# A change to a kernel

A Trainium2 kernel in raw Bass. Each change is traced through the code before it is run; then its result is given, and at the end why.

## The inputs

The reference program's inputs, by name, type and shape:

~~~text
x: float32 [2500, 256]
src: int32 [42500]
dst: int32 [42500]
edge_attr_256: float32 [42500, 256]
edge_attr_64: float32 [42500, 64]
edge_type_8: int32 [42500]
L0_gnn_W1: float32 [8, 256, 256]
L0_gnn_self_w1: float32 [256, 256]
L0_gnn_b1: float32 [256]
L0_gnn_W2: float32 [8, 256, 256]
L0_gnn_self_w2: float32 [256, 256]
L0_gnn_b2: float32 [256]
L1_gnn_W_edge: float32 [64, 64]
L1_gnn_W_n2m: float32 [128, 256]
L1_gnn_Wq: float32 [128, 128]
L1_gnn_bq: float32 [128]
L1_gnn_Wk: float32 [128, 128]
L1_gnn_bk: float32 [128]
L1_gnn_Wv: float32 [128, 128]
L1_gnn_bv: float32 [128]
L1_gnn_We: float32 [128, 64]
L1_gnn_Wskip: float32 [128, 128]
L1_gnn_bskip: float32 [128]
L1_gnn_Wbeta: float32 [1, 384]
L1_gnn_W_m2n: float32 [256, 128]
L2_gnn_W_l1: float32 [256, 256]
L2_gnn_b1: float32 [256]
L2_gnn_W_r1: float32 [256, 256]
L2_gnn_W_l2: float32 [256, 256]
L2_gnn_b2: float32 [256]
L2_gnn_W_r2: float32 [256, 256]
L3_gnn_W1: float32 [256, 256]
L3_gnn_b1: float32 [256]
L3_gnn_W2: float32 [256, 256]
L3_gnn_b2: float32 [256]
~~~

## The kernel

This version passes the check below. Parts that the changes do not touch are left out, as marked.

~~~python
import math
import concourse.bass as bass
from concourse import mybir
from contextlib import ExitStack
F32 = mybir.dt.float32
BF16 = mybir.dt.bfloat16
I32 = mybir.dt.int32
U16 = mybir.dt.uint16
ALU = mybir.AluOpType
ACT = mybir.ActivationFunctionType
AX = mybir.AxisListType
P = 128
N = 2500
E = 42500
D = 256
REL = 8
DM = 128
DR = 64
HEADS = 4
HC = DM // HEADS
NB = -(-N // P)
LAST = N - (NB - 1) * P
NPAD = NB * P
TILES = -(-E // P)
EP = TILES * P
COLS = TILES
CH = 3
TQ = TILES // CH
RING = 16
PAIRS = -(-TILES // 2)
PSLOTS = PAIRS + NB - 1
PRING = 8
# ... lines 33 to 35 left out
GT = P // HEADS
TGROUPS = -(-TILES // GT)
# ... lines 38 to 56 left out
WM = DM + HEADS
WC = D + 1
# ... lines 59 to 64 left out
        self.i, self.step, self.k = i, step, k
# ... lines 66 to 79 left out
def pipeline(eng, count, step, stages, beside=()):
    first, last = max(lead for lead, _ in stages), min(lead for lead, _ in stages)
# ... lines 82 to 86 left out
        for lead, body in stages:
# ... lines 88 to 97 left out
        for lead, body in stages:
# ... lines 99 to 102 left out
        self.eng, self.sem, self.count, self.loop = eng, sem, 0, None
# ... lines 104 to 109 left out
    def step(self, ins):
        ins.then_inc(self.sem, 1)
        self.count += 1
    def link(self, ins):
        self.step(ins)
        self.after()
# ... lines 116 to 122 left out
def build(nc, a, out):
    top = ExitStack()
    def sb(name, shape, dt=F32, ctx=top):
        return ctx.enter_context(nc.sbuf_tensor(name, shape, dt))
    def sem(name):
        return top.enter_context(nc.semaphore(name))
# ... lines 129 to 133 left out
    sums = sb("sums", [P, 2, NB, WC])
    acc, esum = sums[:, 0, :, 0:D], sums[:, 1, :, 0:D]
    degree = sb("degree", [P, NB])
    ring = sb("ring", [P, 2 * PRING, WC])
    tile_index = sb("tile_index", [P, 2, TILES], I32)
    pair_needed = sb("pair_needed", [1, PSLOTS], I32)
    pair_blocks = sb("pair_blocks", [1, PSLOTS], I32)
# ... lines 141 to 151 left out
    onehot = sb("onehot", [P, RING, P])
# ... lines 153 to 156 left out
    ps = top.enter_context(nc.psum_tensor("ps", [P, 8, 512], F32))
# ... lines 158 to 167 left out
    chain = Chain(nc.vector, sem("vector_chain"))
# ... lines 169 to 172 left out
    BANKS = 3
# ... lines 174 to 176 left out
        array, at = spare
# ... lines 178 to 192 left out
            loaded, filled, iotas = (sem(f"in_{n}") for n in ("loaded", "filled", "iotas"))
# ... lines 194 to 196 left out
                def _(sp):
                    sp.dma_start(rec_p[:, :, :].rearrange("p t c -> p (t c)"),
                                 a["records"][0:EP, :].rearrange("(p t) c -> p (t c)", p=P)).then_inc(loaded, 16)
                    sp.dma_start(first_next[:, :], a["records"][COLS:EP + 1:COLS, :]).then_inc(loaded, 16)
                    sp.dma_start(rt[:, :, :, :].rearrange("q c p f -> q c (p f)"),
                                 a["records"][0:EP, :].rearrange("(c q p) f -> q c (p f)", c=CH, q=TQ)).then_inc(rt_loaded, 16)
                @block.gpsimd
                def _(pool):
                    pool.memset(x[:, NB - 1, :], 0.0).then_inc(x_cleared, 1)
                    pool.memset(ones[:, :], 1.0).then_inc(filled, 1)
                    pool.memset(ident[:, :], 1.0).then_inc(filled, 1)
                    pool.wait_ge(filled, 2)
                    pool.affine_select(out=ident[:, :], in_=ident[:, :], pattern=[[1, P]], compare_op=ALU.is_equal,
                                       fill=0.0, base=0, channel_multiplier=-1).then_inc(filled, 1)
                    pool.iota(iota[:, :], [[1, P]], 0, 0, allow_small_or_imprecise_dtypes=True).then_inc(iotas, 1)
                    pool.iota(iota_s[:, :], [[1, ASLOTS]], 0, 0, allow_small_or_imprecise_dtypes=True).then_inc(iotas, 1)
                    pool.iota(iota_t[:, :], [[TQ, CH]], 0, 1, allow_small_or_imprecise_dtypes=True).then_inc(iotas, 1)
                @block.tensor
                def _(pe):
                    pe.wait_ge(filled, 3)
                    pe.wait_ge(counted, 1)
                    pe.matmul(ps[:, 0, 0:1], ones[:, :], count[:, :], start=True, stop=True).then_inc(total, 1)
                @block.vector
                def _(v):
                    c = chain
                    v.wait_ge(filled, 3)
                    v.wait_ge(loaded, 32)
                    c.step(v.tensor_copy(block_f[:, 0:COLS], rec_p[:, :, 0]))
                    c.link(v.tensor_copy(block_f[:, COLS:], first_next[:, 0:1]))
                    c.link(v.tensor_tensor(breaks[:, :], block_f[:, 0:COLS], block_f[:, 1:], ALU.is_gt))
                    v.tensor_reduce(count[:, :], breaks[:, :], AX.X, ALU.add).then_inc(counted, 1)
                    v.wait_ge(total, 1)
                    c.step(v.tensor_scalar(unsorted[:, :], ps[0:1, 0, 0:1], 1.0, None, ALU.min))
# ... lines 230 to 300 left out
                def _(pe):
                    flag = is_unsorted(pe)
                    with pe.If(flag > 0):
                        pe.wait_ge(tri_ready, 1)
                        pe.wait_ge(totals_ready, 1)
                        for k, (b0, b1) in enumerate(bucket_chunks):
                            if k >= 4:
                                pe.wait_ge(prefix_taken, k - 3)
                            pe.matmul(ps[:, 2 * (k % 4), 0:b1 - b0], tri[:, :], tot[:, b0:b1], start=True, stop=True)
                            pe.matmul(ps[:, 2 * (k % 4) + 1, 0:b1 - b0], ones[:, :], tot[:, b0:b1], start=True, stop=True).then_inc(prefix_ready, 1)
# ... lines 311 to 345 left out
    def make_slots():
        with ExitStack() as ctx:
            spare_h, spare_s, spare_sums, spare_more = [h, 0], [s, 0], [sums[:, 0, :, :], 0], [sums[:, 1, :, :], 0]
            first = sb("first", [TQ, 2, CH], I32, ctx)
# ... lines 350 to 373 left out
            loaded, table_ready, product_ready = (sem(f"slots_{n}") for n in ("loaded", "table", "product"))
            PAIR_BEGUN, FIELDS, PAIR_PICK, A_BEGUN, A_PICK, UPTO = range(1, 7)
            PAIRS_OF, ENDPOINTS, TURNED, PAIR_PICKED, A_TILES, A_PICKED, ENDS = 1, 2, 4, 5, 6, 7, 8
            with nc.Block() as block:
# ... lines 378 to 429 left out
                def _(v):
# ... lines 431 to 492 left out
                    v.tensor_reduce(upto[:, 1:2], a_before[:, :], AX.X, ALU.add).then_inc(table_ready, 1)
# ... lines 494 to 529 left out
    stats = sb("stats", [P, NB, 6])
    x_measured, measured_tiles = sem("x_measured"), [0]
# ... lines 532 to 550 stand in the diff
                        c.step(v.bn_aggr(mv[:, b, :], stats[:, b, :]))
                    c.after()
                    v.tensor_scalar(small[:, 0, :], mv[:, :, 1], EPS, None, ALU.add).then_inc(var_ready, 1)
                    v.wait_ge(std_ready, nth)
                    c.link(v.reciprocal(small[:, 2, :], small[:, 1, :]))
# ... lines 556 to 563 stand in the diff
                        act.wait_ge(scale_ready, nth)
                        for b in range(NB):
# ... lines 566 to 585 stand in the diff
            g, n = t // 2, before * TILES + t
            if t % 2 == 0 and g >= PRING:
                pool.wait_ge(pair_freed, before * (PAIRS - PRING) + g - PRING + 1)
            if n >= GSEMS:
                pool.wait_ge(tile_got[n % GSEMS], n // GSEMS * 16)
            pool.indirect_dma_start(ring[:, t % (2 * PRING), 0:table.shape[1]], None, table,
                                    bass.IndirectOffsetOnAxis(ap=tile_index[:, column, t:t + 1], axis=0)).then_inc(tile_got[n % GSEMS], 16)
    def pace_pairs(sp, load=None, loaded=None, used=None, ahead=AHEAD):
        before = passes[0]
# ... lines 595 to 615 left out
    def make_slot_onehot(v, s):
        v.tensor_tensor(onehot[:, 2 * s % RING:2 * s % RING + 2, :], iota[:, :].unsqueeze(1).to_broadcast([P, 2, P]),
                        pair_local[:, s, :].unsqueeze(2).to_broadcast([P, 2, P]), ALU.is_equal).then_inc(slot_hot, 1)
    def slot_needs(pe, s):
        return pe.value_load(pair_needed[0:1, s:s + 1], min_val=1, max_val=PAIRS)
    def sum_slot(pe, s, needed, width=D, more=None):
        before, base = passes[0], passes[0] * PSLOTS
        place = (needed - 1) & (PRING - 1)
        pe.wait_ge(slot_hot, base + s + 1)
        if base + s >= BANKS:
            pe.wait_ge(slot_added, base + s + 1 - BANKS)
        pe.wait_ge(pair_landed, needed + before * PAIRS)
        for j in range(2):
            at = bass.ds(place * 2 + j, 1)
            ins = pe.matmul(ps[:, s % BANKS, 0:width], onehot[:, 2 * s % RING + j, :],
                            ring[:, at, 0:width].rearrange("p o c -> p (o c)"), start=j == 0, stop=j == 1)
        if more is not None:
            for j in range(2):
                at = bass.ds(place * 2 + j, 1)
# ... lines 635 to 637 left out
    def slot_block_of(v, s):
        return bass.ds(v.value_load(pair_blocks[0:1, s:s + 1], min_val=0, max_val=NB - 1), 1)
    def add_slot(v, with_edges, width, s, block):
# ... lines 641 to 644 left out
        if with_edges:
            target = sums[:, :, block, 0:D].rearrange("p a o c -> p (a o) c")
            product = ps[:, s % BANKS, 0:2 * D].rearrange("p (a c) -> p a c", a=2)
        else:
            target = sums[:, 0, block, 0:width].rearrange("p o c -> p (o c)")
            product = ps[:, s % BANKS, 0:width]
# ... lines 651 to 710 left out
    weights_loaded = sem("weights_loaded")
    calls = {"weights": 0, "tile": 0, "store": 0, **{k: 0 for k in range(6)}}
# ... lines 713 to 721 left out
        weights = [sb(f"beside{tiles}_w{q}", [P, 2, D], F32, ctx) for q in range(each)]
# ... lines 723 to 725 left out
        work = {"pe": [], "dve": []}
# ... lines 727 to 746 left out
                nc.tensor.wait_ge(weights_loaded, calls["weights"])
# ... lines 748 to 758 left out
        for q, (first, _, take, write) in enumerate(products):
# ... lines 760 to 763 left out
    def pair_of_rows(source, g, columns):
        rows_of = source[2 * g * P:min(2 * g + 2, TILES) * P, columns]
# ... lines 766 to 773 left out
        for tick, body in work:
# ... lines 775 to 780 left out
    def gather_sum_with_edges(table, column, products=()):
        with ExitStack() as ctx:
            load, pe_work, v_work = node_products(ctx, products)
            features = sb("features", [P, 2 * PRING, D], F32, ctx)
            with nc.Block() as block:
                @block.sync
                def _(sp):
                    load(sp)
                    def pace(source):
                        def load_features(g):
                            j = 2 * g % (2 * PRING)
                            n = min(2 * g + 2, TILES) - 2 * g
                            sp.dma_start(features[:, j:j + n, :], pair_of_rows(source, g, slice(DR, DR + D))).then_inc(edge_in[g % PRING], 16)
                        def features_loaded(g):
                            sp.wait_ge(edge_in[g % PRING], edge_count(g))
                        pace_pairs(sp, load_features, features_loaded)
                    from_sorted(sp, pace)
                @block.gpsimd
                def _(pool):
                    gather_rows(pool, table, column)
                @block.tensor
                def _(pe):
                    needed = slot_needs(pe, 0)
                    for s in range(PSLOTS):
                        sum_slot(pe, s, needed, more=features)
                        if s + 1 < PSLOTS:
                            needed = slot_needs(pe, s + 1)
                        for k in counted_at(s):
                            count_edges(pe, k)
                        beside_slot(pe_work, s)
                @block.scalar
                def _(act):
                    make_code_steps(act, counted_at(0))
                    make_code_steps(act, counted_at(1))
                    for s in range(PSLOTS):
                        make_code_steps(act, counted_at(s + 2))
                        for k in counted_at(s - 2):
                            store_counts(act, k)
                    for s in (PSLOTS - 2, PSLOTS - 1):
                        for k in counted_at(s):
                            store_counts(act, k)
                    counts_stored(act)
                @block.vector
                def _(v):
                    v.wait_ge(breaks_stored, 128)
                    chain.link(v.memset(sums[:, :, :, 0:D], 0.0))
                    sum_slots(v, D, with_edges=True, work=v_work)
        passes[0] += 1
        edge_passes[0] += 1
    def gather_sum(table, column):
        with nc.Block() as block:
            @block.sync
            def _(sp):
                load_weights(sp, w_rel, a["l0_w2"])
                pace_pairs(sp)
            @block.gpsimd
            def _(pool):
                gather_rows(pool, table, column)
            @block.tensor
            def _(pe):
                needed = slot_needs(pe, 0)
                for s in range(PSLOTS):
                    sum_slot(pe, s, needed, WC)
                    if s + 1 < PSLOTS:
                        needed = slot_needs(pe, s + 1)
                    for k in counted_at(s):
                        count_edges(pe, k)
            @block.scalar
            def _(act):
                make_code_steps(act, counted_at(0))
                make_code_steps(act, counted_at(1))
                for s in range(PSLOTS):
                    make_code_steps(act, counted_at(s + 2))
                    for k in counted_at(s - 2):
                        store_counts(act, k)
                for s in (PSLOTS - 2, PSLOTS - 1):
                    for k in counted_at(s):
                        store_counts(act, k)
            @block.vector
            def _(v):
                chain.step(v.memset(ring[:, :, D:WC], 1.0))
                chain.step(v.memset(counts[:, ARING - 1, :], 0.0))
                chain.link(v.memset(sums[:, 0, :, :], 0.0))
                sum_slots(v, WC)
        passes[0] += 1
    def attention(w_e):
        before = passes[0]
        (apart_ready, hot_ready, turned, turned_copied, attrs_picked, attrs_turned, attrs_copied, queried, projected, kve_ready, prod_ready,
         score_ready, collected, scores_turned, scores_copied, walls_loaded, heads_ready) = (
            sem(f"att_{n}") for n in ("apart", "hot", "turned", "turned_copied", "attrs_picked", "attrs_turned", "attrs_copied", "queried",
                                      "projected", "kve", "prod", "score", "collected", "scores_turned", "scores_copied",
                                      "walls", "heads"))
        (ends_ready, ends_turned, carries_ready, carries_turned, delta_ready, delta_turned, p_ready, p_copied, weighed, b_apart,
         b_hot_even, b_hot_odd, b_product, b_added) = (
            sem(f"att_{n}") for n in ("ends", "ends_turned", "carries", "carries_turned", "delta", "delta_turned", "p", "p_copied",
# ... lines 876 to 882 stand in the diff
        with ExitStack() as ctx:
            radial = sb("radial", [P, 2 * PRING, DR], F32, ctx)
# ... lines 885 to 888 left out
            kve = sb("kve", [P, 2 * SPILL, 2, 2, DM], F32, ctx)
            prod = sb("prod", [P, 2, 2 * DM], F32, ctx)
            score = sb("score", [P, 4, 2, HEADS], F32, ctx)
# ... lines 892 to 898 stand in the diff
            weights = scratch(spare_h, P, TGROUPS * GT // 2, 2, HEADS)
# ... lines 900 to 908 left out
            with nc.Block() as block:
                @block.sync
                def _(sp):
                    load_weights(sp, w_sum[0], a["l3_w1_t"])
                    load_weights(sp, w_sum[1], a["l3_w2_t"])
                    def pace(source):
                        def load_attrs(g):
                            j = 2 * g % (2 * PRING)
                            n = min(2 * g + 2, TILES) - 2 * g
                            sp.dma_start(radial[:, j:j + n, :], pair_of_rows(source, g, slice(0, DR))).then_inc(edge_in[g % PRING], 16)
                        def attrs_loaded(g):
                            sp.wait_ge(edge_in[g % PRING], edge_count(g))
# ... lines 921 to 923 left out
                def _(pool):
                    gather_rows(pool, kv_table, 1)
                @block.tensor
                def _(pe):
# ... lines 928 to 949 left out
                    def project_attrs(s):
# ... lines 951 to 953 left out
                        pe.matmul(ps[:, 4 + s % 2, 0:2 * DM], attr_t[:, s % 2, :], w_e[:, :], start=True, stop=True).then_inc(projected, 1)
# ... lines 955 to 983 left out
                    at = slot_block_of(pe, 1)
                    for k in range(PSLOTS):
# ... lines 986 to 991 left out
                        if k + 2 < PSLOTS:
                            at = slot_block_of(pe, k + 2)
# ... lines 994 to 1004 left out
                def _(act):
# ... lines 1006 to 1015 left out
                    def make_onehot(s):
# ... lines 1017 to 1019 left out
                        act.activation(onehot[:, 2 * s % RING:2 * s % RING + 2, :].rearrange("p j e -> p (j e)"), apart[:, s % 2, :], ACT.Relu,
                                       bias=ones[:, 0:1], scale=-1.0).then_inc(hot_ready, 1)
# ... lines 1022 to 1026 left out
                    def pick_attrs(s):
                        needed = act.value_load(pair_needed[0:1, s:s + 1], min_val=1, max_val=PAIRS)
# ... lines 1029 to 1041 left out
                    def spill(n):
                        first, last = n * SPILL, min((n + 1) * SPILL, PSLOTS)
                        act.wait_ge(kve_ready, last)
                        at = n % 2 * SPILL
# ... lines 1046 to 1078 left out
                def _(v):
# ... lines 1080 to 1092 left out
                    def multiply(s):
# ... lines 1094 to 1097 left out
                        v.tensor_tensor(prod[:, s % 2, :].rearrange("p (j c) -> p j c", j=2), kve[:, s % (2 * SPILL), :, 0, :],
                                        ps[:, 6 + s % 2, 0:2 * DM].rearrange("p (j c) -> p j c", j=2), ALU.mult).then_inc(prod_ready, 1)
                    def reduce(s):
# ... lines 1101 to 1103 left out
                        v.tensor_reduce(score[:, s % 4, :, :].rearrange("p j h -> p (j h)"), prod[:, s % 2, :].rearrange("p (a c) -> p a c", c=HC),
                                        AX.X, ALU.add).then_inc(score_ready, 1)
                    def collect(s, needed):
# ... lines 1107 to 1109 left out
                        at = weights[:, bass.ds(needed - 1, 1), :, :].rearrange("p o j h -> p (o j h)")
                        v.tensor_tensor(at, at, score[:, s % 4, :, :].rearrange("p j h -> p (j h)"), ALU.add).then_inc(collected, 1)
                    def tile_peaks(g):
                        if g == 0:
                            v.wait_ge(walls_loaded, 16 * 4 * HEADS)
# ... lines 1115 to 1120 left out
                    def use_sums(j):
                        v.wait_ge(sum_product, j + 1)
                        rows_of = esum[:, j // 2, :]
                        if j % 2 == 0:
                            chain.link(v.tensor_tensor(rows_of, ps[:, 3, D:2 * D], bias["l3_b1"], ALU.add))
                            v.scalar_tensor_tensor(rows_of, rows_of, SLOPE, rows_of, ALU.mult, ALU.max).then_inc(sum_used, 1)
                        else:
                            v.tensor_tensor(rows_of, ps[:, 3, D:2 * D], bias["l3_b2"], ALU.add).then_inc(sum_used, 1)
                    needed = {0: slot_needs(v, 0)}
# ... lines 1130 to 1152 left out
            with nc.Block() as block:
                @block.sync
                def _(sp):
                    for j in range(2):
# ... lines 1157 to 1165 stand in the diff
                    for k in range(0, PSLOTS, 2):
                        if k >= PRING:
                            pool.wait_ge(b_product, k - PRING + 1)
                        for j in range(2):
                            ins = pool.tensor_scalar(onehot[:, 2 * k % RING + j, :], iota[:, :], pair_local[:, k, j:j + 1], None, ALU.is_equal)
                        ins.then_inc(b_hot_even, 1)
                @block.tensor
                def _(pe):
# ... lines 1174 to 1180 left out
                    for g in range(TGROUPS):
                        pe.wait_ge(delta_ready, g + 1)
                        if g >= 4:
                            pe.wait_ge(p_ready, g - 3)
# ... lines 1185 to 1196 stand in the diff
                    def measure_apart_again(k):
                        if k >= 4:
                            act.wait_ge(b_hot_odd, k // 2 - 1)
                        for j in range(2):
                            act.activation(apart[:, k // 2 % 2, j * P:(j + 1) * P], iota[:, :], ACT.Square, bias=pair_local[:, k, j:j + 1],
                                           scale=-1.0).then_inc(b_apart, 1)
                    def make_onehot_again(k):
                        act.wait_ge(b_apart, k + 1)
                        if k >= PRING:
                            act.wait_ge(b_product, k - PRING + 1)
# ... lines 1207 to 1216 stand in the diff
                    make_onehot_again(3)
                    measure_apart_again(5)
# ... lines 1219 to 1231 left out
                def _(v):
                    c = chain
                    for k, e in enumerate((0, P - 1)):
                        v.tensor_tensor(ends[:, k, :, :], peak[:, :, e:e + 1].to_broadcast([P, TGROUPS, GT]),
                                        tile_of[:, :].unsqueeze(1).to_broadcast([P, TGROUPS, GT]), ALU.mult).then_inc(ends_ready, 1)
# ... lines 1237 to 1253 left out
                            c.step(v.scalar_tensor_tensor(peak[:, g, :], walls[:, 2 + k, g, :], carry[:, k, g:g + 1], peak[:, g, :], ALU.add, ALU.max))
                        c.after()
# ... lines 1256 to 1281 stand in the diff
        chunk_base = [calls[k] for k in range(len(outs))]
        calls["tile"] += NB
        for k in range(len(outs)):
            calls[k] += NB
# ... lines 1286 to 1293 left out
        with ExitStack() as ctx:
# ... lines 1295 to 1297 left out
            with nc.Block() as block:
                @block.sync
                def _(sp):
# ... lines 1301 to 1304 left out
                    if store is not None:
# ... lines 1306 to 1308 left out
                        with sp.Fori(0, NB // 2) as i:
                            for j in range(2):
# ... lines 1311 to 1314 left out
                                sp.dma_start(store[bass.ds(i * (2 * P) + j * P, P), :], stage[:, j, 0:store.shape[1]]).then_inc(stage_free[j], 16)
# ... lines 1316 to 1319 left out
                    def _(pool):
                        meanwhile(pool)
                def evacuate(eng, mine):
                    def body(t):
                        for k, (cols, engine, write, staged_out) in enumerate(outs):
                            if engine == mine:
                                eng.wait_ge(multiplied[k], chunk_done(k, t))
                                if staged_out:
                                    eng.wait_ge(stage_free[t.of(2)], (t.turn + stores) * 16 + 16)
                                write(eng, t, ps[:, bank(k, t), 0:cols]).then_inc(taken[k], 1)
                    return body
                @block.scalar
                def _(act):
                    if tiles == 0:
                        act.sem_inc(turned_in, 2)
                    def take_in(t):
                        act.wait_ge(turned_in, tiles + t.plus(1).n)
                        c = 0
                        for take, wide in inputs:
                            ins = take(act, dyn(t), tin[:, t.of(2), c:c + wide])
                            c += wide
                        ins.then_inc(tin_ready, 1)
                    pipeline(act, NB, 2, [(1, take_in), (0, evacuate(act, "act"))])
# ... lines 1343 to 1378 left out
    def load_count_chunk(sp, n, first=0, last=PERCHUNK):
        if n >= 2:
            sp.wait_ge(converted, (n - 1) * NB)
        for w in range(first, last):
            k = n % CHUNKS * PERCHUNK + w
            at = bass.ds(sp.value_load(window_slot[0:1, k:k + 1]), 1)
# ... lines 1385 to 1387 left out
    def average(layer, source, w_mean, write_mean, w_product, write_product, meanwhile=None, measure=False):
# ... lines 1389 to 1393 left out
        with ExitStack() as ctx:
# ... lines 1395 to 1402 left out
            with nc.Block() as block:
                @block.sync
                def _(sp):
                    load_weights(sp, w_self, w_product)
                    load_weights(sp, w, w_mean)
                    for n in range(2, CHUNKS + 1) if layer == 0 else range(CHUNKS + 1, 2 * CHUNKS):
                        load_count_chunk(sp, n)
                if meanwhile is not None:
                    @block.gpsimd
                    def _(pool):
                        meanwhile(pool)
# ... lines 1414 to 1433 left out
                def _(pe):
# ... lines 1435 to 1448 left out
                    def multiply(j):
                        pe.wait_ge(weights_loaded, weights0 + 32)
# ... lines 1451 to 1478 left out
                def _(v):
                    def widen(i):
# ... lines 1481 to 1487 left out
                        v.tensor_tensor(wide[:, i % 4, :].rearrange("p (w d) -> p w d", d=AW), upto[:, :, :, b], below[:, :, :, b],
                                        ALU.subtract).then_inc(converted, 1)
# ... lines 1490 to 1492 left out
                    def use_mean(b):
                        v.wait_ge(meant, block0 + b + 1)
                        v.wait_ge(self_used, product0 + b + 1)
                        write_mean(v, b, ps[:, 6 + b % 2, 0:D]).then_inc(mean_used, 1)
# ... lines 1497 to 1502 stand in the diff
                        c, b = i // NB, i % NB
# ... lines 1504 to 1519 left out
        return act.activation(dest, flat(acc, b), ACT.Copy, scale=small[:, 1, b])
    def copy_to_stage(c0):
        def write(eng, t, psum):
# ... lines 1523 to 1525 left out
    def add_to(dest, other, c0=0):
        def write(eng, t, psum):
            n = psum.shape[1]
            d = dest[:, dyn(t), c0:c0 + n].rearrange("p o c -> p (o c)")
            return eng.tensor_tensor(d, psum, d if other is None else other[:, 0:n], ALU.add)
        return write
    def add_to_stage(other):
# ... lines 1533 to 1540 stand in the diff
    stage = ring[:, :, :].rearrange("p r c -> p (r c)")[:, 0:RING * D].rearrange("p (j n) -> p j n", j=2)
    rows_written, row_stores = sem("rows_written"), [0]
    def store_rows(table, array):
        row_stores[0] += 1
        with nc.Block() as block:
            @block.sync
            def _(sp):
                sp.dma_start(rows(table), array[:, :, 0:D]).then_inc(rows_written, 16)
                sp.wait_ge(rows_written, 16 * row_stores[0])
# ... lines 1550 to 1553 left out
    def into(dest, other):
        return lambda v, b, psum: v.tensor_tensor(flat(dest, b), psum, flat(dest, b) if other is None else other, ALU.add)
    pool_added, pool_adds = sem("pool_added"), [0]
    def add_bias_to_x(name):
        def work(pool):
            pool_adds[0] += 1
# ... lines 1560 to 1565 stand in the diff
    low_hot = sb("low_hot", [P, 4, P], BF16, counting)
    counts = sb("counts", [P, ARING, ASTEP], U16, counting)
# ... lines 1568 to 1576 left out
    layernorm("norm0", write=False, outputs=store_walls)
    relational(0, lambda act, b, dest: normalised(act, dest, b), table0,
               self_out=[(D, "dve", add_to(s, bias["l0_b1"]), False)])
# ... lines 1580 to 1595 stand in the diff
    w_e = sb("w_e", [P, 2 * DM], F32, edge_weights)
    att = ExitStack()
    w_n2m = sb("w_n2m", [P, 1, D], F32, att)
    w_cat = sb("w_cat", [P, 1, 4 * DM], F32, att)
    def load_att_weights(sp):
        load_weights(sp, w_n2m, a["w_n2m"])
        load_weights(sp, w_cat, a["w_qskv_t"])
        calls["weights"] += 48
# ... lines 1604 to 1632 stand in the diff
    attention(w_e)
    edge_weights.close()
    dense = ExitStack()
    count_in = sb("count_in", [P, 2, PERCHUNK, ASTEP], U16, dense)
    w_out = sb("w_out", [P, 1, D], F32, dense)
    counts_loaded = [sem(f"dense_loaded{j}") for j in range(2)]
# ... lines 1639 to 1647 stand in the diff
                sp.dma_start(wbeta[:, :], a["wbeta"].to_broadcast([P, 3 * DM])).then_inc(loaded, 16)
                load_weights(sp, w_out, a["w_m2n_t"])
                load_count_chunk(sp, 0)
            @block.scalar
# ... lines 1652 to 1657 stand in the diff
                o, diff, xr = h[:, :, 0:DM], h[:, :, DM:D], s[:, :, DM:D]
# ... lines 1659 to 1678 stand in the diff
    project("att_out", [(plain(h), DM)], None, D, [(D, "dve", add_to(x, None), False)], weights=w_out, measure=True,
            issue=lambda sp: load_count_chunk(sp, 1, 0, PERCHUNK * 5 // 8))
# ... lines 1681 to 1687 stand in the diff
    def relu_mean_to_s(v, b, psum):
        chain.link(v.scalar_tensor_tensor(s[:, b, :], psum, small[:, 1, b:b + 1], s[:, b, :], ALU.mult, ALU.add))
        return v.tensor_scalar(s[:, b, :], s[:, b, :], 0.0, None, ALU.max)
    def self_to_x(v, b, psum):
# ... lines 1692 to 1707 stand in the diff
            sp.wait_ge(finished, b1)
            sp.dma_start(out[b0 * P:b1 * P, :].rearrange("(b p) f -> p b f", p=P), x[:, b0:b1, :]).then_inc(written, 16)
        sp.wait_ge(finished, NB)
# ... lines 1711 to 1750 left out
~~~

## The check

Each version is built for the chip and then run in the instruction-level simulator with its race detector on. The run must end, and the outputs must be finite and agree with the reference within bounds. A version can fail by a data race, a semaphore race, a deadlock, NaN or inf, wrong values, a read of memory that it has not written, or a refusal by the build. The simulator fills memory that was never written with NaN and refuses most reads of bytes that still belong to an earlier tile.

## Change 1, to the kernel above

~~~diff
--- before.py
+++ after.py
@@ -532,19 +532,31 @@
     normed, norm_tiles = sem("normed"), [0]
     def normalised(act, dest, b):
         return act.activation(dest, x[:, b, :].rearrange("p o c -> p (o c)"), ACT.Relu, bias=small[:, 3, b], scale=small[:, 2, b])
-    def layernorm(name, write=True, measured=False, meanwhile=None, outputs=None, follow=None):
+    def layernorm(name, write=True, measured=False, meanwhile=None, outputs=None, first=None, on_pe=None, on_act=None, on_pool=None, ready=None):
         with ExitStack() as ctx:
             mv = sb(f"{name}_mv", [P, NB, 2], F32, ctx)
             norms[0] += 1
             nth = norms[0]
             with nc.Block() as block:
+                if outputs is not None:
+                    @block.sync
+                    def _(sp):
+                        outputs(sp)
+                if on_pool is not None:
+                    @block.gpsimd
+                    def _(pool):
+                        on_pool(pool)
                 @block.vector
                 def _(v):
                     c = chain
+                    if first is not None:
+                        first(c, v)
                     if measured:
                         v.wait_ge(x_measured, measured_tiles[0])
                     else:
                         for b in range(NB):
+                            if b == SHARED and ready is not None:
+                                v.wait_ge(ready, pool_adds[0])
                             c.step(v.bn_stats(stats[:, b, :], x[:, b, :]))
                         c.after()
                     for b in range(NB):
@@ -556,8 +568,14 @@
                     v.scalar_tensor_tensor(small[:, 3, :], mv[:, :, 0], -1.0, small[:, 2, :], ALU.mult, ALU.mult).then_inc(scale_ready, 1)
                     if meanwhile is not None:
                         meanwhile(v)
+                if on_pe is not None:
+                    @block.tensor
+                    def _(pe):
+                        on_pe(pe)
                 @block.scalar
                 def _(act):
+                    if on_act is not None:
+                        on_act(act)
                     act.wait_ge(var_ready, nth)
                     act.activation(small[:, 1, :], small[:, 0, :], ACT.Sqrt).then_inc(std_ready, 1)
                     if write:
@@ -566,20 +584,6 @@
                             act.activation(h[:, b, :], x[:, b, :], ACT.Relu, bias=small[:, 3, b:b + 1],
                                            scale=small[:, 2, b:b + 1]).then_inc(normed, 1)
                         norm_tiles[0] += NB
-                if outputs is not None:
-                    @block.sync
-                    def _(sp):
-                        outputs(sp)
-                if follow is not None:
-                    @block.gpsimd
-                    def _(pool):
-                        FOUR = 4
-                        for b in range(0, NB, FOUR):
-                            pool.wait_ge(normed, norm_tiles[0] - NB + b + FOUR)
-                            pool.tensor_tensor(x[:, b:b + FOUR, :], x[:, b:b + FOUR, :],
-                                               bias[follow].unsqueeze(1).to_broadcast([P, FOUR, D]), ALU.add).then_inc(pool_added, 1)
-                        pool_adds[0] += NB // FOUR
-                        pool.wait_ge(pool_added, pool_adds[0])
     def gather_rows(pool, table, column):
         before = passes[0]
         for t in range(TILES):
@@ -876,7 +880,7 @@
                                       "weighed", "b_apart", "b_hot_even", "b_hot_odd", "b_product", "b_added"))
         spilled = [sem(f"att_spilled{j}") for j in range(2)]
         sum_turned, sum_copied, sum_product, sum_used = (sem(f"att_sum_{n}") for n in ("turned", "copied", "product", "used"))
-        SPILL = 3
+        SPILL, MSGS = 3, 8
         spills = -(-PSLOTS // SPILL)
         def done_by(g):
             return min((g + 1) * GT // 2 + NB - 2, PSLOTS - 1)
@@ -892,7 +896,8 @@
             walls = sb("walls", [P, 4, TGROUPS, P], F32, ctx)
             w_sum = [sb(f"w_sum{q}", [P, 2, D], F32, ctx) for q in range(2)]
             sum_t = sb("sum_t", [P, D], F32, ctx)
-            msg = kve[:, :, :, :, :].rearrange("p s j a c -> p (s j a c)")[:, 0:4 * 2 * WM].rearrange("p (s j c) -> p s j c", s=4, j=2)
+            msg = kve[:, :, :, :, :].rearrange("p s j a c -> p (s j a c)")[:, 0:MSGS * 2 * WM].rearrange("p (s j c) -> p s j c", s=MSGS, j=2)
+            again = ring[:, :, :].rearrange("p s c -> p (s c)")[:, 0:RING * 2 * DM].rearrange("p (s c) -> p s c", s=RING)
             running = radial[0:HEADS, :, :].rearrange("p s c -> p (s c)")[:, 0:2 * TGROUPS * GT].rearrange("p (k t) -> p k t", k=2)
             carries = onehot_t[0:HEADS, :, :].rearrange("p s c -> p (s c)")[:, 0:2 * TGROUPS * GT].rearrange("p (k t) -> p k t", k=2)
             spare_h = [h, 0]
@@ -1157,9 +1162,9 @@
                         sp.wait_ge(spilled[j], (spills + 1 - j) // 2 * 16)
                     for n in range(PSLOTS // 2):
                         if n >= PRING:
-                            sp.wait_ge(weighed, 2 * (n - PRING + 1))
+                            sp.wait_ge(weighed, n - PRING + 1)
                         j = n % PRING
-                        sp.dma_start(ring[:, 2 * j:2 * j + 2, 0:2 * DM],
+                        sp.dma_start(again[:, 2 * j:2 * j + 2, :],
                                      ve_store[:, 2 * n:2 * n + 2, :, :].rearrange("p s j c -> p s (j c)")).then_inc(edge_in[j], 16)
                 @block.gpsimd
                 def _(pool):
@@ -1185,12 +1190,12 @@
                         pe.transpose(ps[:, g % 4, 0:P], alpha_t[:, g, :], ident[:, :]).then_inc(delta_turned, 1)
                     for k in range(PSLOTS):
                         pe.wait_ge(b_hot_odd if k % 2 else b_hot_even, k // 2 + 1)
-                        pe.wait_ge(weighed, k + 1)
-                        pe.wait_ge(p_copied, k + 1)
+                        if k % 2 == 0:
+                            pe.wait_ge(weighed, k // 2 + 1)
                         if k >= BANKS:
                             pe.wait_ge(b_added, k + 1 - BANKS)
                         for j in range(2):
-                            ins = pe.matmul(ps[:, 4 + k % BANKS, 0:WM], onehot[:, 2 * k % RING + j, :], msg[:, k % 4, j, :], start=j == 0, stop=j == 1)
+                            ins = pe.matmul(ps[:, 4 + k % BANKS, 0:WM], onehot[:, 2 * k % RING + j, :], msg[:, k % MSGS, j, :], start=j == 0, stop=j == 1)
                         ins.then_inc(b_product, 1)
                 @block.scalar
                 def _(act):
@@ -1207,10 +1212,10 @@
                         act.activation(onehot[:, 2 * k % RING:2 * k % RING + 2, :].rearrange("p j e -> p (j e)"), apart[:, k // 2 % 2, :], ACT.Relu,
                                        bias=ones[:, 0:1], scale=-1.0).then_inc(b_hot_odd, 1)
                     def copy_p(k):
-                        needed = act.value_load(pair_needed[0:1, k:k + 1])
-                        if k >= 4:
-                            act.wait_ge(b_product, k - 3)
-                        act.copy(msg[:, k % 4, :, DM:WM], weights[:, bass.ds(needed - 1, 1), :, :].rearrange("p o j h -> p (o j) h")).then_inc(p_copied, 1)
+                        needed = act.value_load(pair_needed[0:1, k:k + 1], min_val=1, max_val=PAIRS)
+                        if k >= MSGS:
+                            act.wait_ge(b_product, k - MSGS + 1)
+                        act.copy(msg[:, k % MSGS, :, DM:WM], weights[:, bass.ds(needed - 1, 1), :, :].rearrange("p o j h -> p (o j) h")).then_inc(p_copied, 1)
                     measure_apart_again(1)
                     measure_apart_again(3)
                     make_onehot_again(1)
@@ -1256,26 +1261,25 @@
                     for g in range(TGROUPS):
                         v.tensor_tensor(alpha_t[:, g, :], alpha_t[:, g, :], peak[:, g, :], ALU.subtract).then_inc(delta_ready, 1)
                     def weigh(k):
-                        v.wait_ge(p_copied, k + 1)
+                        v.wait_ge(p_copied, k + 2)
                         j = k % RING
                         v.wait_ge(edge_in[j // 2], edge_count(k // 2))
-                        p = msg[:, k % 4, :, DM:WM].unsqueeze(3).to_broadcast([P, 2, HEADS, HC])
-                        v.tensor_tensor(msg[:, k % 4, :, 0:DM].rearrange("p j (h c) -> p j h c", h=HEADS),
-                                        ring[:, j, 0:2 * DM].rearrange("p (j h c) -> p j h c", j=2, h=HEADS), p, ALU.mult).then_inc(weighed, 1)
+                        rows_of = msg[:, k % MSGS:k % MSGS + 2, :, :].rearrange("p s j c -> p (s j) c")
+                        v.tensor_tensor(rows_of[:, :, 0:DM].rearrange("p q (h c) -> p q h c", h=HEADS),
+                                        again[:, j:j + 2, :].rearrange("p s c -> p (s c)").rearrange("p (q h c) -> p q h c", q=4, h=HEADS),
+                                        rows_of[:, :, DM:WM].unsqueeze(3).to_broadcast([P, 4, HEADS, HC]), ALU.mult).then_inc(weighed, 1)
                     def add(k, at):
                         v.wait_ge(b_product, k + 1)
                         if k:
                             v.wait_ge(b_added, k)
                         into_acc = acc[:, at, 0:WM].rearrange("p o c -> p (o c)")
                         v.tensor_tensor(into_acc, ps[:, 4 + k % BANKS, 0:WM], into_acc, ALU.add).then_inc(b_added, 1)
-                    at = bass.ds(v.value_load(pair_blocks[0:1, 0:1]), 1)
-                    for k in range(PSLOTS + 2):
+                    weigh(0)
+                    for k in range(2, PSLOTS + 2, 2):
                         if k < PSLOTS:
                             weigh(k)
-                        if k >= 2:
-                            if k > 2:
-                                at = bass.ds(v.value_load(pair_blocks[0:1, k - 2:k - 1]), 1)
-                            add(k - 2, at)
+                        for one in (k - 2, k - 1):
+                            add(one, slot_block_of(v, one))
     def project(name, inputs, source, width, outs, weights=None, store=None, meanwhile=None, measure=False, issue=None):
         kt = sum(w for _, w in inputs) // P
         tiles, stores = calls["tile"], calls["store"]
@@ -1497,6 +1501,7 @@
                         if measure:
                             v.wait_ge(mean_used, block0 + b + 1)
                             v.bn_stats(stats[:, b, :], x[:, b, :]).then_inc(x_measured, 1)
+                            v.tensor_tensor(esum[:, b, :], x[:, b, :], esum[:, b, :], ALU.add)
                     for i in range(3):
                         widen(i)
                     for i in range(steps):
@@ -1533,8 +1538,11 @@
         def write(eng, t, psum):
             return eng.tensor_tensor(stage[:, t.of(2), 0:psum.shape[1]], psum, other[:, 0:psum.shape[1]], ALU.add)
         return write
-    def on_all(fn):
+    def on_all(fn, on_pool):
         with nc.Block() as block:
+            @block.gpsimd
+            def _(pool):
+                on_pool(pool)
             @block.vector
             def _(v):
                 fn(chain, v)
@@ -1560,6 +1568,13 @@
             pool.tensor_tensor(x[:, :, :], x[:, :, :], bias[name].unsqueeze(1).to_broadcast([P, NB, D]), ALU.add).then_inc(pool_added, 1)
             pool.wait_ge(pool_added, pool_adds[0])
         return work
+    SHARED = NB * 2 // 3
+    def pool_half(work):
+        def body(pool):
+            pool_adds[0] += 1
+            work(pool).then_inc(pool_added, 1)
+            pool.wait_ge(pool_added, pool_adds[0])
+        return body
     bias = {n: biases[:, k, :] for k, n in enumerate(BIASES)}
     counting = ExitStack()
     code_hot = sb("code_hot", [P, 8, ASTEP], BF16, counting)
@@ -1580,16 +1595,16 @@
     gather_sum(table0, 0)
     def hidden0(c, v):
         c.link(v.tensor_copy(degree[:, :], sums[:, 0, :, D]))
-        c.link(v.tensor_tensor(h[:, :, :], acc[:, :, 0:D], s[:, :, :], ALU.add))
-    on_all(hidden0)
+        c.link(v.tensor_tensor(h[:, 0:SHARED, :], acc[:, 0:SHARED, 0:D], s[:, 0:SHARED, :], ALU.add))
+    on_all(hidden0, pool_half(lambda pool: pool.tensor_tensor(h[:, SHARED:, :], acc[:, SHARED:, 0:D], s[:, SHARED:, :], ALU.add)))
     relational(1, rectified(h), table1, meanwhile=add_bias_to_x("l0_b2"))
     relational_block.close()
     gather_sum_with_edges(table1, 0, [(0, a["l0_w2"][:, REL * D:], lambda v, b, tin: v.tensor_scalar(tin[:, :], flat(h, b), 0.0, None, ALU.max),
                                        into(x, None))])
     counting.close()
     def residual0(c, v):
-        c.link(v.tensor_tensor(x[:, :, :], x[:, :, :], acc[:, :, 0:D], ALU.add))
-    on_all(residual0)
+        v.memset(w_e[:, :], 0.0).then_inc(w_e_cleared, 1)
+        c.link(v.tensor_tensor(x[:, 0:SHARED, :], x[:, 0:SHARED, :], acc[:, 0:SHARED, 0:D], ALU.add))
     edge_weights = ExitStack()
     w_edge = sb("w_edge", [DR, 2 * DR], F32, edge_weights)
     we_t = sb("we_t", [DR, DM], F32, edge_weights)
@@ -1604,29 +1619,24 @@
         for k in range(2):
             sp.dma_start(w_edge[:, k * DR:(k + 1) * DR], a["w_edge"]).then_inc(weights_loaded, 16)
         sp.dma_start(we_t[:, :], a["we_t"]).then_inc(weights_loaded, 16)
-    layernorm("norm1", write=False, outputs=load_att_weights)
+    w_att = sb("w_att", [P, 2, 4 * DM], F32, att)
+    product, w_e_cleared = sem("att_w_product"), sem("att_w_e_cleared")
+    def multiply_att_weights(pe):
+        pe.wait_ge(weights_loaded, calls["weights"])
+        for k in range(2):
+            pe.matmul(ps[:, k, :], w_n2m[:, 0, k * P:(k + 1) * P], w_cat[:, 0, :], start=True, stop=True).then_inc(product, 1)
+        pe.matmul(ps[:, 2, 0:DM], w_edge[:, :], we_t[:, :], start=True, stop=True).then_inc(product, 1)
+    def copy_att_weights(act):
+        for k in range(2):
+            act.wait_ge(product, k + 1)
+            act.copy(w_att[:, k, :], ps[:, k, :])
+        act.wait_ge(w_e_cleared, 1)
+        act.wait_ge(product, 3)
+        for k in range(2):
+            act.copy(w_e[k * DR:(k + 1) * DR, k * DM:(k + 1) * DM], ps[k * DR:(k + 1) * DR, 2, 0:DM])
+    layernorm("norm1", write=False, outputs=load_att_weights, first=residual0, ready=pool_added,
+              on_pool=pool_half(lambda pool: pool.tensor_tensor(x[:, SHARED:, :], x[:, SHARED:, :], acc[:, SHARED:, 0:D], ALU.add)), on_pe=multiply_att_weights, on_act=copy_att_weights)
     with att:
-        w_att = sb("w_att", [P, 2, 4 * DM], F32, att)
-        product, w_e_cleared = sem("att_w_product"), sem("att_w_e_cleared")
-        with nc.Block() as block:
-            @block.tensor
-            def _(pe):
-                pe.wait_ge(weights_loaded, calls["weights"])
-                for k in range(2):
-                    pe.matmul(ps[:, k, :], w_n2m[:, 0, k * P:(k + 1) * P], w_cat[:, 0, :], start=True, stop=True).then_inc(product, 1)
-                pe.matmul(ps[:, 2, 0:DM], w_edge[:, :], we_t[:, :], start=True, stop=True).then_inc(product, 1)
-            @block.vector
-            def _(v):
-                v.memset(w_e[:, :], 0.0).then_inc(w_e_cleared, 1)
-            @block.scalar
-            def _(act):
-                for k in range(2):
-                    act.wait_ge(product, k + 1)
-                    act.copy(w_att[:, k, :], ps[:, k, :])
-                act.wait_ge(w_e_cleared, 1)
-                act.wait_ge(product, 3)
-                for k in range(2):
-                    act.copy(w_e[k * DR:(k + 1) * DR, k * DM:(k + 1) * DM], ps[k * DR:(k + 1) * DR, 2, 0:DM])
         project("att_in", [(lambda act, b, dest: normalised(act, dest, b), D)], None, 4 * DM,
                 [(D, "dve", add_to(s, bias["l1_qs"]), False), (D, "dve", add_to_stage(bias["l1_kv"]), True)],
                 weights=w_att, store=kv_table)
@@ -1639,9 +1649,10 @@
     converted = sem("dense_converted")
     with ExitStack() as fin:
         wbeta = sb("wbeta", [P, 3 * DM], F32, fin)
+        wsum = sb("wsum", [P, D], F32, fin)
         col = sb("col", [P, 4, NB], F32, fin)
         inv = sb("inv", [P, NB, HEADS], F32, fin)
-        loaded, logit, sig = sem("beta_loaded"), sem("beta_logit"), sem("beta_sigmoid")
+        loaded, logit, sig, scaled, received = (sem(f"beta_{n}") for n in ("loaded", "logit", "sigmoid", "scaled", "received"))
         with nc.Block() as block:
             @block.sync
             def _(sp):
@@ -1652,6 +1663,13 @@
             def _(act):
                 act.wait_ge(logit, 1)
                 act.activation(col[:, 3, :], col[:, 2, :], ACT.Sigmoid).then_inc(sig, 1)
+            @block.gpsimd
+            def _(pool):
+                pool.wait_ge(loaded, 16)
+                pool.tensor_tensor(wsum[:, DM:D], wbeta[:, DM:2 * DM], wbeta[:, 2 * DM:3 * DM], ALU.subtract).then_inc(received, 1)
+                pool.wait_ge(received, 1)
+                pool.wait_ge(scaled, 1)
+                pool.tensor_tensor(acc[:, :, DM:D], s[:, :, DM:D], wsum[:, DM:D].unsqueeze(1).to_broadcast([P, NB, DM]), ALU.mult).then_inc(received, 1)
             @block.vector
             def _(v):
                 c = chain
@@ -1659,20 +1677,19 @@
                 def over_nodes(row):
                     return row.unsqueeze(1).to_broadcast([P, NB, DM])
                 heads = acc[:, :, 0:DM].rearrange("p b (h c) -> p b h c", h=HEADS)
-                c.link(v.tensor_scalar(inv[:, :, :], acc[:, :, DM:WM], 1e-16, None, ALU.add))
+                v.tensor_scalar(inv[:, :, :], acc[:, :, DM:WM], 1e-16, None, ALU.add).then_inc(scaled, 1)
+                v.wait_ge(scaled, 1)
                 c.link(v.reciprocal(inv[:, :, :], inv[:, :, :]))
                 for head in range(HEADS):
                     c.step(v.tensor_tensor(h[:, :, head * HC:(head + 1) * HC], heads[:, :, head, :],
                                            inv[:, :, head:head + 1].to_broadcast([P, NB, HC]), ALU.mult))
                 c.after()
-                c.link(v.tensor_tensor(diff, o, xr, ALU.subtract))
+                c.step(v.tensor_tensor(diff, o, xr, ALU.subtract))
                 v.wait_ge(loaded, 16)
-                c.step(v.tensor_tensor(acc[:, :, 0:DM], o, over_nodes(wbeta[:, 0:DM]), ALU.mult))
-                c.link(v.tensor_tensor(acc[:, :, DM:D], xr, over_nodes(wbeta[:, DM:2 * DM]), ALU.mult))
-                c.link(v.tensor_reduce(col[:, 0, :], acc[:, :, 0:D], AX.X, ALU.add))
-                c.link(v.tensor_tensor(acc[:, :, 0:DM], diff, over_nodes(wbeta[:, 2 * DM:3 * DM]), ALU.mult))
-                c.link(v.tensor_reduce(col[:, 1, :], acc[:, :, 0:DM], AX.X, ALU.add))
-                v.tensor_tensor(col[:, 2, :], col[:, 0, :], col[:, 1, :], ALU.add).then_inc(logit, 1)
+                c.link(v.tensor_tensor(wsum[:, 0:DM], wbeta[:, 0:DM], wbeta[:, 2 * DM:3 * DM], ALU.add))
+                c.link(v.tensor_tensor(acc[:, :, 0:DM], o, over_nodes(wsum[:, 0:DM]), ALU.mult))
+                v.wait_ge(received, 2)
+                v.tensor_reduce(col[:, 2, :], acc[:, :, 0:D], AX.X, ALU.add).then_inc(logit, 1)
                 v.wait_ge(sig, 1)
                 c.link(v.tensor_tensor(diff, diff, col[:, 3, :].unsqueeze(2).to_broadcast([P, NB, DM]), ALU.mult))
                 c.link(v.tensor_tensor(o, o, diff, ALU.subtract))
@@ -1681,7 +1698,7 @@
     def inverse_counts(v):
         chain.link(v.tensor_scalar(small[:, 0, :], degree[:, :], 1.0, None, ALU.max))
         chain.link(v.reciprocal(small[:, 1, :], small[:, 0, :]))
-    layernorm("norm2", measured=True, meanwhile=inverse_counts, follow="l2_b2",
+    layernorm("norm2", measured=True, meanwhile=inverse_counts,
               outputs=lambda sp: load_count_chunk(sp, 1, PERCHUNK * 5 // 8, PERCHUNK))
     def self_to_s(v, b, psum):
         return v.tensor_tensor(s[:, b, :], psum, bias["l2_b1"], ALU.add)
@@ -1692,16 +1709,15 @@
         return v.tensor_tensor(x[:, b, :], psum, x[:, b, :], ALU.add)
     def mean_to_x(v, b, psum):
         return v.scalar_tensor_tensor(x[:, b, :], psum, small[:, 1, b:b + 1], x[:, b, :], ALU.mult, ALU.add)
-    average(0, h, a["l2_w1"][0:D, :], relu_mean_to_s, a["l2_w1"][D:2 * D, :], self_to_s)
+    average(0, h, a["l2_w1"][0:D, :], relu_mean_to_s, a["l2_w1"][D:2 * D, :], self_to_s, meanwhile=add_bias_to_x("l2_b2"))
     average(1, s, a["l2_w2"][0:D, :], mean_to_x, a["l2_w2"][D:2 * D, :], self_to_x, measure=True)
     dense.close()
     finished, written = sem("finished"), sem("written")
     before = norm_tiles[0]
     def finish(v):
-        chain.link(v.tensor_tensor(s[:, :, :], x[:, :, :], esum[:, :, :], ALU.add))
         for b in range(NB):
             v.wait_ge(normed, before + b + 1)
-            v.tensor_tensor(x[:, b, :], s[:, b, :], h[:, b, :], ALU.add).then_inc(finished, 1)
+            v.tensor_tensor(x[:, b, :], esum[:, b, :], h[:, b, :], ALU.add).then_inc(finished, 1)
     def write_out(sp):
         half = NB // 2
         for b0, b1 in ((0, half), (half, NB - 1)):
~~~

### Trace

1. The diff, hunk by hunk.
 - `layernorm`: the `sync` and `gpsimd` blocks move in front of `vector`. It gains `first`, `ready`, `on_pe`, `on_act` and `on_pool`. `follow` goes, with its x bias add.
 - `SPILL, MSGS = 3, 8`: `msg` grows from 4 to 8 slots over `kve`, and `again` becomes a packed view of `ring`.
 - The sync load loop counts `weighed` in pairs.
 - PE, `copy_p` and `weigh`/`add` work by pairs, with `msg[:, k % MSGS]`.
 - `average`: an unsignalled `esum += x` when `measure` is set.
 - `on_all`, `SHARED = 13`, `pool_half`: h and x sums are split between VectorE and GpSimd.
 - norm1 takes in the residual, the w_e memset, the att weight products (banks 0 to 2) and their copies; `w_att` is allocated earlier.
 - Beta block: `wsum`, `scaled`, `received`, and a GpSimd half of the logit product.
 - norm2 loses `follow`; average(0) gets `meanwhile=add_bias_to_x("l2_b2")`; `finish` reads esum directly.

2. Moved blocks in `layernorm`. `multiply_att_weights` waits on `calls["weights"]`, which `load_att_weights` raises (`calls["weights"] += 48`). The sync body now stands before the PE body, so the wait sees the raised count. `v.wait_ge(ready, pool_adds[0])` likewise follows the gpsimd body, where `pool_adds[0] += 1`. Adds so far: hidden0 is 1, l0_b2 is 2, norm1 is 3, one increment each, so the wait for 3 needs the norm1 add itself.

3. norm1 data. VectorE clears w_e with an increment of `w_e_cleared`, then adds x[0:13] through `c.link`. GpSimd adds x[13:20]. `bn_stats` for b = 0..12 follows the link; at b = 13 the `ready` wait stands. Writes and reads are disjoint or ordered. All operands are SBUF, legal for GpSimd.

4. norm1 hang and banks. ScalarE waits product 1, 2, w_e_cleared, product 3, then var_ready. VectorE waits on ScalarE only at std_ready, after var_ready; PE waits on DMA only. No cycle. ScalarE reads bank 0 while PE fills bank 1, and reads bank 2 only after product 3: no bank is shared. `w_e` and `w_e_cleared` are assigned before layernorm runs. w_att grows the peak during norm1 by the 160 bytes of mv, which is small.

5. hidden0. VectorE writes h[0:13], GpSimd h[13:20], from acc and s finished in earlier blocks. GpSimd waits for its own add before the block ends. Clean.

6. Sizes in attention. N and E give NB = 20, TILES = 333, PAIRS = 167, PSLOTS = 186. kve holds 6·2·2·128 = 3072 elements; msg needs 8·2·132 = 2112. `again` needs 16·256 = 4096 of ring's 16·257 = 4112. Both fit.

7. Shapes in `weigh`. `rows_of` merges (s j) with steps 264 and 132, so one step, q = 4. `again[:, j:j+2]` flattens to 512 = 4·4·32. The store order s, j, c matches q. The p operand broadcasts [P, 4, 4] to [P, 4, 4, 32]. k % 8 is even, so k % 8 + 2 never passes 8.

8. Semaphores by hand. weigh(0) waits p_copied 2 and makes weighed 1; PE k = 0 waits 1, and k = 1 rides on it, PE matmuls starting and completing in program order. Middle k = 100: weigh waits p_copied 102; copy_p(101) waits b_product 94, so PE 93 is done and slots 4 and 5 are free; PE 100 waits weighed 51, which weigh(100) makes. Last: weigh(184) makes 93 and PE 184 waits 93; the k = 186 trip adds 184 and 185. Every slot is added once.

9. Can it lock? PE 93 needs b_added 91, that is adds 0..90. VectorE issues adds through 97 before weigh(100). `make_onehot_again(k)` waits b_product k − 7, a lag of eight slots. The ScalarE loop order is left out, but the eight-slot msg lag exceeds the old four. Nothing printed closes a cycle.

10. Ring reload. Load n waits weighed n − 7, which weigh of pair n − 8 makes. For n = 8 it is 1, from weigh(0). Same slot, ordered.

11. Do the wider msg slots meet a spill in flight? Spill 61 (the last of 62) reads kve slots 3 to 5, elements 1536 on; old msg ended at 1056, while new slots 5 to 7 reach 2112. The columns 0:DM are written after `edge_in`, whose loads follow sync's waits on both `spilled[j]`. `copy_p` writes columns DM:WM before that. Its wait on `spilled`, if any, lies in left-out ScalarE lines (1046 to 1078, 1219 to 1231). Even the old slots needed spill 60 finished, so some ordering exists there; whether it covers half 1 is not printed. This stays a risk, not a finding.

12. Beta algebra: o·w0 + xr·w1 + (o − xr)·w2 = o·(w0 + w2) + xr·(w1 − w2), which is what wsum holds. GpSimd overwrites acc[DM:D], including the denominators DM:WM, only after `scaled`, raised by their reader. GpSimd's second op reads the `wsum` columns that its first op wrote; `pool.wait_ge(received, 1)` orders the two. VectorE overwrites acc[0:DM] after the head products and `c.after()`, and reduces after its link and `received` 2.

13. l2_b2 bias. norm2 finishes reading x before average(0). The printed average(0) writers target s; x gains mean and self only in average(1). GpSimd waits for its add. No overlap.

14. esum. In average(1) the add follows `mean_used` for block b, so x is final. Each esum block is touched once. `finish` reads it in a later block, behind `normed`, reached through later VectorE increments; the VectorE queue is strict FIFO. Is a signal missing? Completion is carried by those later instructions and the block end. The sum esum + x + h is unchanged. The old `s` write is gone with its only printed reader.

15. Weighing. No printed line yields a certain fault. The riskiest new access is copy_p into msg slots 5 to 7 beside the last spill, whose closing wait is not printed; the riskiest printed one is the overwrite of msg by weigh, closed by `act.wait_ge(b_product, k - MSGS + 1)` through `v.wait_ge(p_copied, k + 2)`. The forecast is a pass, with a data race as the alternative.

Verdict before the run: it passes the check (chance of passing: 76 in 100).

### Result

The version passed the check.

## Why change 1 passed

A near version failed with a data race:

~~~text
RaceCondition: Single-core race (core 0)
WRITE(sums) without proper synchronization with prior op READ(sums) which is DVE instruction #3367, but this WRITE is only synchronized with DVE instructions through #3366.
Prior Instruction I-78284 : DVE TensorScalarPtr out=[dt.float32@inv_set:[[80, 128], [1, 80]]] in=[dt.float32@sums_set+128:[[10280, 128], [257, 20], [1, 4]], 0.0000000000000001] op0=AluOpType.add reverse0=False op1=AluOpType.bypass reverse1=False apply_transpose=False is_tensor_scalar_addr=False is_scalar_tensor_tensor=False is_tensor_tensor_scan=False negate_second_output=False  update:S[vector_chain]++1
[cut]
~~~

From that version to this one:

~~~diff
--- before.py
+++ after.py
@@ -1669,4 +1669,5 @@
                 pool.tensor_tensor(wsum[:, DM:D], wbeta[:, DM:2 * DM], wbeta[:, 2 * DM:3 * DM], ALU.subtract).then_inc(received, 1)
                 pool.wait_ge(received, 1)
+                pool.wait_ge(scaled, 1)
                 pool.tensor_tensor(acc[:, :, DM:D], s[:, :, DM:D], wsum[:, DM:D].unsqueeze(1).to_broadcast([P, NB, DM]), ALU.mult).then_inc(received, 1)
             @block.vector
@@ -1677,5 +1678,6 @@
                     return row.unsqueeze(1).to_broadcast([P, NB, DM])
                 heads = acc[:, :, 0:DM].rearrange("p b (h c) -> p b h c", h=HEADS)
-                c.link(v.tensor_scalar(inv[:, :, :], acc[:, :, DM:WM], 1e-16, None, ALU.add))
+                v.tensor_scalar(inv[:, :, :], acc[:, :, DM:WM], 1e-16, None, ALU.add).then_inc(scaled, 1)
+                v.wait_ge(scaled, 1)
                 c.link(v.reciprocal(inv[:, :, :], inv[:, :, :]))
                 for head in range(HEADS):
~~~

The weakest place is the beta block. Two engines share `acc` there.

VectorE reads the denominators `acc[:, :, DM:WM]`, columns 128 to 131. GpSimd overwrites `acc[:, :, DM:D]`, columns 128 to 255. The Trainium skill's architecture overview states that engines run in parallel and synchronize only through semaphores.

The reader carries `.then_inc(scaled, 1)`, and GpSimd issues `pool.wait_ge(scaled, 1)` before its multiply, so the overwrite follows the read. `v.wait_ge(scaled, 1)` also makes `inv` complete before the reciprocal.

The near version lacked both. Its reader raised only `vector_chain`, and the GpSimd multiply waited for `received`, which its own first instruction raises, and through `loaded` for a DMA. The message names the reader: I-78284, offset 128, 20 blocks of step 257, 4 columns, scalar 1e-16. That is the `inv` instruction. The write was ordered only through DVE #3366, one short of #3367. The cut text does not print the writer; it is likely the GpSimd multiply, because the added wait stands directly before it.

The rule that decides, that within one block a write needs a wait that covers another engine's earlier read, fits the message and agrees with that page.

The trace in hindsight. Step 12 decided it: it names the columns DM:WM inside the overwritten range and `scaled`, "raised by their reader", as the order. That is the fault of the near version.

One description in step 1 is false: "PE, `copy_p` and `weigh`/`add` work by pairs". Only `weigh` handles two slots per instruction. `copy_p(k)` and `add` still serve one slot each, and PE still loops over all 186, halving its `weighed` waits and dropping its `p_copied` waits. Step 8 counts this correctly. Step 4 is also wrong on memory: `w_att` is `[P, 2, 4 * DM]` in fp32, so its earlier allocation adds 4096 bytes per partition during norm1, and the 160 bytes are only the size of `mv`, which now stands beside it.

Steps 9 and 11 rested on left-out ScalarE lines; step 14 assumed that later instructions and the block end carry completion of the unsignalled `esum` add. The run settles these doubts in the simulator: no deadlock, no race of `copy_p` with spill 61, none on `esum`. A chip was not run.

To carry over. When work moves to another engine and overwrites columns that the first engine still reads, intersect the two column ranges and check that the writer's wait covers that exact reader. A wait on the writer's own earlier instruction gives no such order.
